# A change to a kernel

A Trainium2 kernel in raw Bass. Each change is traced through the code before it is run; then its result is given, and at the end why.

## The inputs

From the reference program:

~~~python
kernel_name = 'mk_sandwich_d1_jaxref_r8_dc7ed8'
~~~

The reference program's inputs, by name, type and shape:

~~~text
L0_attn_x: float32 [16, 256, 128]
L0_attn_Wq: float32 [8, 128, 16]
L0_attn_bq: float32 [8, 16]
L0_attn_Wk: float32 [8, 128, 16]
L0_attn_bk: float32 [8, 16]
L0_attn_Wv: float32 [8, 128, 16]
L0_attn_bv: float32 [8, 16]
L0_attn_Wc2q: float32 [8, 16, 8]
L0_attn_bc2q: float32 [8, 8]
L0_attn_Wo: float32 [128, 128]
L0_attn_bo: float32 [128]
L0_attn_g1: float32 [128]
L0_attn_beta1: float32 [128]
L0_attn_g2: float32 [128]
L0_attn_beta2: float32 [128]
L0_attn_W1: float32 [128, 512]
L0_attn_b1: float32 [512]
L0_attn_Wm: float32 [512, 8]
L0_attn_bm: float32 [8]
L0_attn_Wqo: float32 [8, 512]
L0_attn_bqo: float32 [512]
L0_attn_W2: float32 [512, 128]
L0_attn_b2: float32 [128]
L0_ffn_gate_w: float32 [128, 8]
L0_ffn_w1: float32 [8, 128, 512]
L0_ffn_b1: float32 [8, 512]
L0_ffn_w2: float32 [8, 512, 128]
L0_ffn_b2: float32 [8, 128]
~~~

## The kernel

This version passes the check below. Parts that the changes do not touch are left out, as marked.

~~~python
from contextlib import ExitStack
import concourse.bass as bass
from concourse import mybir
F32 = mybir.dt.float32
BF16 = mybir.dt.bfloat16
FP16 = mybir.dt.float16
I32 = mybir.dt.int32
ALU = mybir.AluOpType
ACT = mybir.ActivationFunctionType
AX_X = mybir.AxisListType.X
AX_XY = mybir.AxisListType.XY
RMAX = bass.bass_isa.ReduceOp.max
P = 128
PI = 3.141592653589793
LN_EPS = 1e-05
EPS_COS = 1e-08
MAGIC = 1.5 * 2.0 ** 23
# ... lines 18 to 25 left out
):
    NB, S, C = x_d.shape
    H, _, HD = Wq.shape
    NQ = Wc2q.shape[2]
    FF = W1.shape[1]
    NE, _, EF = ew1.shape
    assert C == P and H * HD == P and S == 2 * P and FF == 4 * P and EF == 4 * P
    TPB = S // P
    NT = NB * TPB
    GT = 4
    NG = NT // GT
    NH = 2
    GH = NG // NH
    TH = NT // NH
# ... lines 40 to 42 left out
    EC = EF // P
    HP = H // 2
    UW = 2 * TPB * S
    VW = HD + 1
    KC = 6 * HD
# ... lines 48 to 55 stand in the diff
        def sb(name, shape, dt=F32):
            return ctx.enter_context(nc.sbuf_tensor(name, shape, dt))
        def sem(name):
            return ctx.enter_context(nc.semaphore(name))
        ps = ctx.enter_context(nc.psum_tensor("ps", [P, 8, 512], F32))
# ... lines 61 to 66 left out
        u_sb = sb("u_sb", [P, NT, P])
        projf = proj[:, :]
        srow = projf[:, 0:NT * ROW].rearrange("p (t n) -> p t n", t=NT)
# ... lines 70 to 102 left out
        rt = arena[:, 0:6 * NT * NE].rearrange("p (a t e) -> p a t e", a=6, t=NT)
        q_off = [6 * NT * NE]
        def late(n):
            v = arena[:, q_off[0]:q_off[0] + n]
            q_off[0] += n
# ... lines 108 to 114 stand in the diff
        assert q_off[0] <= 13 * 512
        mv_all = sb("mv_all", [P, 2, NT])
        zrow = sb("zrow", [P, ROW])
# ... lines 118 to 120 left out
        late_s = sb("late_s", [P, 2496])
        qm = late_s[:, 0:8 * TH * NQ].rearrange("p (h k t n) -> p h k t n", h=NH, k=4, t=TH)
        tl = late_s[:, 1024:1024 + 20 * NT].rearrange("p (k t) -> p k t", k=20)
        ex = late_s[:, 1664:1664 + NT * NX].rearrange("p (t n) -> p t n", t=NT)
        lx = late_s[:, 1984:1984 + 2 * NT * NE].rearrange("p (k t e) -> p k t e", k=2, t=NT)
        wuv, b_row, b_perm = (late_s[:, 256 * i:256 * i + 256].rearrange("p (a n) -> p a n", a=2) for i in range(3))
        b_row, b_perm = b_row[0:1], b_perm[0:1]
        vb = sb("vb", [P, NT, H * VW + 16])
# ... lines 129 to 142 left out
        wm_sb = sb("wm_sb", [P, FC, NQ])
# ... lines 144 to 150 stand in the diff
        bA_bc = sb("bA_bc", [P, NQ])
# ... lines 152 to 155 left out
        be2c_bc = sb("be2c_bc", [P, C])
# ... lines 157 to 172 left out
        zsq = gb[:, 0, :, :]
        gw_sb = vecs[:, 0:NE]
# ... lines 175 to 185 stand in the diff
        mtok = sb("mtok", [P, 2, TPB, 2, H // 2], BF16)
# ... lines 187 to 193 left out
        qk_d = [nc.dram_tensor(f"qk_parts{i}", [6, P, S], BF16).ap() for i in range(2)]
        u_d = [nc.dram_tensor(f"u_parts{i}", [2, 2, P // 2, S], FP16).ap() for i in range(2)]
        m_d = [nc.dram_tensor(f"m_parts{i}", [2, H // 2, S], BF16).ap() for i in range(2)]
# ... lines 197 to 202 stand in the diff
            return bufs if shape is None else [v.rearrange("p (a n) -> p a n", a=shape) for v in bufs]
        xf = x_all[:, :, :].rearrange("p t c -> p (t c)")
        fw1 = cut_up(bigf, 0, EF, None, DEPTH)
        fw2 = cut_up(bigf, DEPTH * EF, EC * C, EC, DEPTH)
        frow = cut_up(xf, 0, RS * ROW, RS, DEPTH)
        a0 = 6 * NT * NE
        fg = cut_up(arena, a0, EC * TS, EC, 2)
        fxT = cut_up(arena, a0 + 2 * EC * TS, TS, None, 2)
        fxr = cut_up(xf, DEPTH * RS * ROW, RS * C, RS, 2)
# ... lines 212 to 218 stand in the diff
        fidx = sb("fidx", [P, DEPTH, RS], I32)
        fst = sb("fst", [P, 2, RS, 10])
# ... lines 221 to 244 left out
        dve_own = sem("dve_own")
# ... lines 246 to 266 left out
        h_done = sem("h_done")
# ... lines 268 to 275 stand in the diff
        f_rows = [sem(f"f_rows{i}") for i in range(DEPTH)]
        f_out = [sem(f"f_out{i}") for i in range(DEPTH)]
        fs = {n: sem("f_" + n) for n in (
            "bias xr xT_ps xT h_ps g y_ps yT y_tr wy st var r veps idx idxa nrm res").split()}
# ... lines 280 to 289 left out
        g_cos = gb[:, 0:2, :, :].rearrange("p a t n -> p (a t n)")
# ... lines 291 to 302 stand in the diff
            return not isinstance(i, int) or 0 <= DEPTH * i + j < NS
        def apart(eng):
            eng.sem_inc(stood, 1)
        block = ctx.enter_context(nc.Block())
        def T(k, h):
            return tl[:, k, h * TH:(h + 1) * TH]
        def rows(g, lo, hi):
            return srow[:, g * GT:(g + 1) * GT, lo:hi]
        def t_of(g):
            return u_sb[:, g * GT:(g + 1) * GT, :]
# ... lines 313 to 322 left out
        PARTS = [slice(0, 2 * GT), slice(2 * GT, NT)]
# ... lines 324 to 349 left out
        def _(sp):
# ... lines 351 to 399 left out
            def get_u(b):
                i = b % 2
                sp.wait_ge(u_put[i], 32 * (b // 2 + 1))
                if b >= 2:
                    sp.wait_ge(unit_ready, unit_no["cos", b - 2, HP - 1] + 1)
                q, k = (u_d[i][s].rearrange("j (n h) s -> (j n) h s", h=H) for s in range(2))
                for lo in (0, 16):
                    sp.dma_start(uqT[i][lo:lo + 16, :, :], q).then_inc(u_in[i], 16)
# ... lines 408 to 414 left out
                sp.dma_start(m_d[r].rearrange("a h s -> (a h) s"), mrow[:, r, :]).then_inc(m_put[r], 16)
# ... lines 416 to 424 stand in the diff
            put_qk(1)
# ... lines 426 to 433 left out
            def body(b, par, first, last, slow):
                put_max(b, 1)
# ... lines 436 to 442 stand in the diff
                if not last:
                    put_max(b + 1, 0)
                if b + 2 < NB:
                    get_qk(b + 2)
# ... lines 447 to 475 stand in the diff
            nc.gpsimd.memset(ident[:, :], 0.0).then_inc(consts_ready, 1)
# ... lines 477 to 479 left out
            for m in (ident, ident_b, ident_h):
                nc.gpsimd.affine_select(out=m[:, :], in_=m[:, :], compare_op=ALU.not_equal, fill=1.0, base=0,
                                        pattern=[[-1, P]], channel_multiplier=1).then_inc(consts_ready, 1)
            nc.gpsimd.memset(mhalf[:, :], -0.5).then_inc(consts_ready, 1)
            nc.gpsimd.memset(one[:, :], 1.0).then_inc(consts_ready, 1)
            nc.gpsimd.memset(vb[:, :, 0:H * VW].rearrange("p t (h n) -> p t h n", h=H)[:, :, :, HD:VW], 1.0).then_inc(consts_ready, 1)
            nc.gpsimd.memset(vb[:, :, H * VW:H * VW + 16], 1.0).then_inc(consts_ready, 1)
# ... lines 487 to 493 left out
            nc.gpsimd.memset(ones[:, :], 1.0).then_inc(consts_ready, 1)
# ... lines 495 to 497 left out
            nc.gpsimd.affine_select(out=tri[:, :], in_=ones[:, :], compare_op=ALU.is_gt, fill=0.0, base=0,
# ... lines 499 to 505 stand in the diff
            def pool_rstd(g):
                pool.wait_ge(st_var, g + 1)
                of_g = mv_all[:, 1, g * GT:(g + 1) * GT]
                nc.gpsimd.tensor_tensor(of_g, of_g, mhalf[:, 0:GT], ALU.pow).then_inc(st_rstd, 1)
            own_steps = [0]
            def chain(ins):
                own_steps[0] += 1
                ins.then_inc(pool_own, 1)
                pool.wait_ge(pool_own, own_steps[0])
            def split_qk(b):
                par = b % 2
                x, to = qk32[par], parts[par]
# ... lines 518 to 570 left out
            def body(b, par, first, last, slow):
                split_max(b, 1)
                if b + 2 < NB:
                    split_u(b + 2)
                    split_qk(b + 2)
                if not last:
                    split_max(b + 1, 0)
                xb = x_all[:, b * TPB:(b + 1) * TPB, :]
                nc.gpsimd.tensor_tensor(xb, xb, mv_all[:, 0, b * TPB:(b + 1) * TPB].unsqueeze(2).to_broadcast([P, TPB, C]), ALU.subtract)
            split_max(0, 0)
            batches(pool, body, False)
            pool.wait_ge(h_done, NB + 1)
# ... lines 583 to 589 stand in the diff
            def std_y(h):
                root(T(0, h), T(1, h), step["va"], step["ra"], h + 1)
# ... lines 592 to 631 stand in the diff
                par = j % 2
                pool.wait_ge(fs["var"], s + 1)
                apart(pool)
                nc.gpsimd.tensor_scalar(fst[:, par, :, 8], fst[:, par, :, 7], LN_EPS, None, ALU.add).then_inc(fs["veps"], 1)
                pool.wait_ge(fs["veps"], s + 1)
                nc.gpsimd.tensor_tensor(fst[:, par, :, 9], fst[:, par, :, 8], mhalf[:, 0:RS], ALU.pow).then_inc(fs["r"], 1)
            def f_store(i, j):
                s = DEPTH * i + j
                pool.wait_ge(fs["idx"], s + 1)
                pool.wait_ge(fs["res"], s + 1)
                apart(pool)
                for t in range(RS):
                    nc.gpsimd.indirect_dma_start(out2, bass.IndirectOffsetOnAxis(ap=fidx[:, j, t:t + 1], axis=0),
                                                 fres[j][:, t, :], None, bounds_check=NT * P - 1,
                                                 oob_is_err=False).then_inc(f_out[j], 16)
            def f_body(i, j):
                f_rstd(i, j)
                before = after(i, j, -1)
# ... lines 650 to 656 stand in the diff
                act.dma_start(wraw[:, i, :].rearrange("p (h d) -> p h d", h=H), w.rearrange("h c d -> c h d")).then_inc(qkv_loaded, 16)
# ... lines 658 to 773 left out
            def tanh(h):
                act.wait_ge(step["q8"], h + 1)
                nc.scalar.activation(qm[:, h, 2, :, :], qm[:, h, 0, :, :], ACT.Tanh).then_inc(step["tanh"], 1)
            def cos(h):
                act.wait_ge(step["ang"], h + 1)
                nc.scalar.activation(qm[:, h, 3, :, :], qm[:, h, 1, :, :], ACT.Sin, bias=halfpi[:, 0:1], scale=-2 * PI).then_inc(step["cos"], 1)
            def turn_qe(g):
                act.wait_ge(step["qe_ps"], g + 1)
                if g >= 2:
                    act.wait_ge(step["z_ps"], g - 1)
                nc.scalar.copy(qeT[g % 2], ps[:, g % 2, 0:P]).then_inc(step["qeT"], 1)
            def square_z(g):
                act.wait_ge(step["z_ps"], g + 1)
                if g:
                    act.wait_ge(step["zsq"], 2 * g)
                for i in range(GT):
                    t = g * GT + i
# ... lines 791 to 808 stand in the diff
                if g == NG - 1:
                    tanh(0)
# ... lines 811 to 819 left out
# ... lines 820 to 858 stand in the diff
                nc.scalar.copy(fxT[j % 2], ps[:, 0, 0:TS]).then_inc(fs["xT"], 1)
            def f_body(i, j):
                s = DEPTH * i + j
                par = j % 2
                for c in range(EC):
                    if c % 2 == 0:
                        act.wait_ge(fs["h_ps"], s * (EC // 2) + c // 2 + 1)
                    bias = fbias[:, s, c:c + 1] if isinstance(s, int) else fbias[:, bass.ds(s, 1), c:c + 1].rearrange("p s c -> p (s c)")
                    nc.scalar.activation(fg[par][:, c, :], ps[:, 1 + 2 * par + c // 2, (c % 2) * TS:(c % 2 + 1) * TS], ACT.Gelu,
                                         bias=bias).then_inc(fs["g"], 1)
# ... lines 869 to 873 left out
                bias = fbias[:, s, EC:EC + 1] if isinstance(s, int) else fbias[:, bass.ds(s, 1), EC:EC + 1].rearrange("p s c -> p (s c)")
# ... lines 875 to 883 left out
        def _(pe):
# ... lines 885 to 1148 left out
                nc.tensor.matmul(ps[:, 1, :], wo_c[:, :], aT[g % 2], start=True, stop=True).then_inc(step["y_ps"], 1)
# ... lines 1150 to 1162 left out
            def turn_qe(g):
# ... lines 1164 to 1166 left out
                flat = qe9[g // GH].rearrange("p t n -> p (t n)")
                c = (g % GH) * P
                nc.tensor.transpose(ps[:, g % 2, 0:P], flat[:, c:c + P], ident[:, :]).then_inc(step["qe_ps"], 1)
# ... lines 1170 to 1189 left out
            for h in range(NH):
                for g in range(GH * h, GH * (h + 1)):
                    if g % GH == 0:
                        turn_qe(g)
                        turn_qe(g + 1)
# ... lines 1195 to 1204 stand in the diff
                if exists(*after(i, j, -1)):
# ... lines 1206 to 1209 left out
            def f_up(i, j):
                s = DEPTH * i + j
                par = j % 2
                pe.wait_ge(f_w[j], 32 * (i + 1))
# ... lines 1214 to 1226 left out
            def f_back(i, j):
                s = DEPTH * i + j
                pe.wait_ge(fs["yT"], s + 1)
                if exists(*after(i, j, -1)):
                    pe.wait_ge(fs["wy"], s)
                for t in range(RS):
                    mm = nc.tensor.transpose(ps[:, 6, t * P:(t + 1) * P], fyT[j % 2][:, t * P:(t + 1) * P], ident[:, :])
                mm.then_inc(fs["y_tr"], 1)
# ... lines 1235 to 1242 left out
            f_in(0, 0)
# ... lines 1244 to 1250 stand in the diff
            def chain(ins):
                own_steps[0] += 1
                ins.then_inc(dve_own, 1)
                dve.wait_ge(dve_own, own_steps[0])
            dve.sem_inc(h_done, 1)
            nc.vector.memset(zrow[:, :], 0.0).then_inc(zfill, 1)
# ... lines 1257 to 1322 left out
            for i in range(2):
                last = nc.vector.tensor_tensor(u_row[:, i * w:(i + 1) * w], ps[0:1, 5, (2 + i) * w:(3 + i) * w], bc2q_row[:, :], ALU.add)
# ... lines 1325 to 1488 left out
                nc.vector.tensor_scalar(T(0, h).rearrange("p (g i) -> p g i", i=GT), turned(h, 32, 1)[:, :, :, 0], LN_EPS, None, ALU.add).then_inc(step["va"], 1)
# ... lines 1490 to 1494 left out
                nc.vector.tensor_tensor(q, q, bA_bc[:, :].unsqueeze(1).to_broadcast([P, TH, NQ]), ALU.add).then_inc(step["q8"], 1)
            def fold(h):
# ... lines 1497 to 1502 left out
                nc.vector.tensor_scalar(a, a, 0.5, None, ALU.min).then_inc(step["ang"], 1)
            def queries(h):
                dve.wait_ge(step["tanh"], h + 1)
                dve.wait_ge(step["cos"], h + 1)
                chain(nc.vector.tensor_tensor(qm[:, h, 2, :, :], qm[:, h, 2, :, :], qm[:, h, 3, :, :], ALU.mult))
                dve.wait_ge(step["sa"], h + 1)
                nc.vector.tensor_tensor(qe9[h][:, :, 0:NQ], qm[:, h, 2, :, :], over_q(qe9[h][:, :, NQ]), ALU.mult).then_inc(step["qe"], 1)
            def weigh(g):
                for p in range(2):
                    t = g * GT + 2 * p
                    dve.wait_ge(step["zsq"], 2 * g + p + 1)
# ... lines 1514 to 1536 stand in the diff
                chain(nc.vector.tensor_tensor(lw, gt, T(3, h).unsqueeze(2).to_broadcast([P, TH, NE]), ALU.mult))
                chain(nc.vector.tensor_tensor(lw, lw, bg_bc[:, 0:NE].unsqueeze(1).to_broadcast([P, TH, NE]), ALU.add))
# ... lines 1539 to 1565 stand in the diff
            first_sum(GH + 2)
# ... lines 1567 to 1570 left out
            var_y(1)
# ... lines 1572 to 1657 stand in the diff
                nc.vector.tensor_tensor(to[:, :, 0:EC], eb1_sb[:, e:e + 1, :].to_broadcast([P, NS, EC]),
                                        by.to_broadcast([P, NS, EC]), ALU.mult)
# ... lines 1660 to 1662 left out
            nc.vector.sem_inc(fs["bias"], 1)
# ... lines 1664 to 1687 left out
            def f_finish(i, j):
                s = DEPTH * i + j
                par = j % 2
                dve.wait_ge(fs["r"], s + 1)
                for t in range(RS):
                    nr = nc.vector.tensor_scalar(fwy[par][:, t, :], fwy[par][:, t, :], fst[:, par, t, 6:7], fst[:, par, t, 9:10],
                                                 ALU.subtract, ALU.mult)
                nr.then_inc(fs["nrm"], 1)
                dve.wait_ge(fs["nrm"], s + 1)
                for t in range(RS):
                    add = nc.vector.scalar_tensor_tensor(fres[j][:, t, :], frow[j][:, t, 0:C], frow[j][:, t, C + 3:C + 4], fwy[par][:, t, :],
                                                         ALU.add, ALU.add)
                add.then_inc(fs["res"], 1)
            def f_body(i, j):
                f_weigh(i, j)
# ... lines 1703 to 1709 stand in the diff
# ... lines 1710 to 1730 left out
~~~

## The check

Each version is built for the chip and then run in the instruction-level simulator with its race detector on. The run must end, and the outputs must be finite and agree with the reference within bounds. A version can fail by a data race, a semaphore race, a deadlock, NaN or inf, wrong values, a read of memory that it has not written, or a refusal by the build. The simulator fills memory that was never written with NaN and refuses most reads of bytes that still belong to an earlier tile.

## Change 1, to the kernel above

~~~diff
--- before.py
+++ after.py
@@ -48,8 +48,11 @@
     KU = 4 * NQ
     TS = 256
     RS = TS // P
-    NS = NT * P // TS + NE
-    ROW = C + 4
+    XS = (NT * P - NE) // TS
+    NS = XS + NE
+    RB = NT * P // TS + 1
+    NBLK = RB * NE // 2 + 1
+    ROW = C + 5
     assert UW == 1024 and H * NQ * 2 == P
     ctx = ExitStack()
     with ctx:
@@ -108,7 +111,6 @@
             return v
         aT = [late(GT * P) for i in range(2)]
         ysq = [late(GT * P) for i in range(2)]
-        tsq = [late(GT * P) for i in range(2)]
         qe9 = [late(TH * 32).rearrange("p (t n) -> p t n", t=TH) for i in range(NH)]
         qeT = [late(P) for i in range(2)]
         acc_s = late(GT * P)[0:64]
@@ -144,7 +146,7 @@
         b1c = sb("b1c", [P, FC])
         bm_row = sb("bm_row", [1, NQ])
         b2_row = sb("b2_row", [1, C])
-        xs_d = nc.dram_tensor("sorted_rows", [NS * TS, ROW], F32).ap()
+        xs_d = nc.dram_tensor("sorted_rows", [NBLK * TS, ROW], F32).ap()
         e9 = sb("e9", [1, P])
         one = sb("one", [1, P])
         wA = sb("wA", [P, NQ])
@@ -175,11 +177,19 @@
         tri = sb("tri", [P, P])
         ones = sb("ones", [P, P])
         pref = sb("pref", [P, NE])
-        tile_no = sb("tile_no", [P, NS])
+        side = sb("side", [P, NE])
+        row_from = sb("row_from", [P, NE])
+        blk_from = sb("blk_from", [P, NE])
+        expert_no = sb("expert_no", [P, NE])
+        extra_no = sb("extra_no", [P, XS])
+        diag = sb("diag", [P, NE, NE])
+        seg = sb("seg", [P, NE * TH])
+        seg_in = sb("seg_in", [P, NE, TH])
+        tri_m = sb("tri_m", [P, P])
         tok_id = sb("tok_id", [P, NT])
         rs = sb("rs", [P, 8, NT])
         sl_i = sb("sl_i", [P, NT], I32)
-        exp_i = sb("exp_i", [P, NS], I32)
+        exp_i = sb("exp_i", [P, 2, NS], I32)
         eb1_sb = sb("eb1_sb", [P, NE, EC])
         eb2_sb = sb("eb2_sb", [P, NE])
         mxs = sb("mxs", [P, 2, TPB, H])
@@ -197,6 +207,7 @@
         hsum = sb("hsum", [P, TPB, H])
         small = sb("small", [P, 8])
         flag = sb("flag", [P, 1], I32)
+        ZA = NBLK * RS // (2 * NB)
         DEPTH = 6
         def cut_up(flat, off, n, shape, depth):
             bufs = [flat[:, off + i * n:off + (i + 1) * n] for i in range(depth)]
@@ -212,7 +223,10 @@
         fyT = cut_up(arena, a0 + 2 * (EC + 1) * TS, TS, None, 2)
         fwy = cut_up(arena, a0 + 2 * (EC + 2) * TS, RS * C, RS, 2)
         fres = cut_up(arena, a0 + 2 * (EC + 3) * TS, RS * C, RS, DEPTH)
-        assert a0 + (2 * EC + 6 + DEPTH) * TS <= 13 * 512 and NS % DEPTH == 0
+        assert a0 + (2 * EC + 6 + DEPTH) * TS <= 13 * 512
+        ROUNDS = (NS + DEPTH - 1) // DEPTH
+        REST = NS - DEPTH * (ROUNDS - 1)
+        assert DEPTH <= NE and REST >= 4
         fbias = sb("fbias", [P, NS, EC + 1])
         fpart = sb("fpart", [P, NS, EC + 1])
         fidx_f = sb("fidx_f", [P, DEPTH, RS])
@@ -268,8 +282,8 @@
         zfill = sem("zfill")
         z_stored = sem("z_stored")
         step = {n: sem("c_" + n) for n in (
-            "zero at_ps aT y_ps y xg ysq p1 acc acT va ra qe q8 tanh ang cos sa qe_ps qeT z_ps zsq t tsq red "
-            "vb rb vc rc nm a1 ab x2c sqx redx vd rd xr ids").split()}
+            "zero at_ps aT y_ps y xg ysq p1 acc acT va ra qe q8 tanh ang cos sa qe_ps qeT z_ps zsq t tsq "
+            "vb rb vc rc s1 x2c sqx vd rd xr ids").split()}
         rsem = {n: sem("r_" + n) for n in "p e x i s".split()}
         scat = sem("scat")
         f_w = [sem(f"f_w{i}") for i in range(DEPTH)]
@@ -291,12 +305,12 @@
         def f_loop(eng, body):
             for j in range(DEPTH):
                 body(0, j)
-            with eng.Fori(1, NS // DEPTH - 1) as i:
+            with eng.Fori(1, ROUNDS - 1) as i:
                 i = eng.snap(i)
                 for j in range(DEPTH):
                     body(i, j)
-            for j in range(DEPTH):
-                body(NS // DEPTH - 1, j)
+            for j in range(REST):
+                body(ROUNDS - 1, j)
         def after(i, j, d):
             return i + (j + d) // DEPTH, (j + d) % DEPTH
         def exists(i, j):
@@ -416,9 +430,12 @@
             def get_max(b, r):
                 sp.wait_ge(m_put[r], 16 * (b + 1))
                 sp.dma_start(cqT[b % 3][KC:KC + 2, 4 * r:4 * r + 4, :], m_d[r]).then_inc(m_in[r], 16)
-            zv = xs_d.rearrange("(q p r) n -> q p r n", q=NB, p=P)
-            def zeros(i):
-                sp.dma_start(zv[i], zrow[:, :].unsqueeze(1).to_broadcast([P, NS * TS // P // NB, ROW])).then_inc(z_stored, 16)
+            zv = xs_d.rearrange("(p r) n -> p r n", p=P)
+            z_at = [0]
+            def zeros(n):
+                lo = z_at[0]
+                z_at[0] += n
+                sp.dma_start(zv[:, lo:lo + n, :], zrow[:, :].unsqueeze(1).to_broadcast([P, n, ROW])).then_inc(z_stored, 16)
             sp.wait_ge(zfill, 1)
             put_qk(0)
             get_qk(0)
@@ -436,7 +453,7 @@
                 if 2 <= b + 1 < NB:
                     get_u(b + 1)
                 get_max(b, 1)
-                zeros(b)
+                zeros(ZA)
                 if b + 2 < NB:
                     put_qk(b + 2)
                     put_u(b + 2)
@@ -447,29 +464,39 @@
                 if not last:
                     get_max(b + 1, 0)
             batches(sp, body, False)
+            left = NBLK * RS - z_at[0]
+            for i in range(4):
+                zeros(left * (i + 1) // 4 - left * i // 4)
+            sp.wait_ge(h_done, NB + 1)
+            def weights_in(j, e):
+                sp.dma_start(fw1[j], ew1[e].rearrange("e c f -> (e c) f")).then_inc(f_w[j], 16)
+                sp.dma_start(fw2[j], ew2[e].rearrange("e (c p) n -> p (e c) n", p=P)).then_inc(f_w[j], 16)
+            def rows_in(j, blk):
+                sp.dma_start(frow[j], xs_d.rearrange("(s t p) n -> s p t n", p=P, t=RS)[blk].rearrange(
+                    "s p t n -> p (s t) n")).then_inc(f_rows[j], 16)
+            for j in range(DEPTH):
+                weights_in(j, slice(j, j + 1))
+            sp.wait_ge(scat, 16 * NT)
+            for j in range(DEPTH):
+                blk = RB * (j // 2) + (RB - 1) * (j % 2)
+                rows_in(j, slice(blk, blk + 1))
             sp.wait_ge(rsem["x"], 1)
             def tile_in(i, j):
                 s = DEPTH * i + j
-                e = sp.value_load(exp_i[0:1, s:s + 1] if isinstance(s, int) else exp_i[0:1, bass.ds(s, 1)],
-                                  min_val=0, max_val=NE - 1)
-                if exists(i - 1, j):
-                    sp.wait_ge(fs["y_ps"], s - DEPTH + 1)
-                sp.dma_start(fw1[j], ew1[bass.ds(e, 1)].rearrange("e c f -> (e c) f")).then_inc(f_w[j], 16)
-                sp.dma_start(fw2[j], ew2[bass.ds(e, 1)].rearrange("e (c p) n -> p (e c) n", p=P)).then_inc(f_w[j], 16)
-                if exists(i - 1, j):
-                    sp.wait_ge(fs["res"], s - DEPTH + 1)
-                elif j == 0:
-                    sp.wait_ge(scat, 16 * NT)
-                sp.dma_start(frow[j], xs_d.rearrange("(s t p) n -> s p t n", p=P, t=RS)[bass.ds(s, 1)].rearrange(
-                    "s p t n -> p (s t) n")).then_inc(f_rows[j], 16)
-            for j in range(DEPTH):
-                tile_in(0, j)
-            with sp.Fori(1, NS // DEPTH) as i:
+                e, blk = (sp.value_load(exp_i[0:1, k, s:s + 1] if isinstance(s, int) else
+                                        exp_i[0:1, k, bass.ds(s, 1)], min_val=0, max_val=m) for k, m in ((0, NE - 1), (1, NBLK - 1)))
+                sp.wait_ge(fs["y_ps"], s - DEPTH + 1)
+                weights_in(j, bass.ds(e, 1))
+                sp.wait_ge(fs["res"], s - DEPTH + 1)
+                rows_in(j, bass.ds(blk, 1))
+            with sp.Fori(1, ROUNDS - 1) as i:
                 i = sp.snap(i)
                 for j in range(DEPTH):
                     tile_in(i, j)
+            for j in range(REST):
+                tile_in(ROUNDS - 1, j)
             for j in range(DEPTH):
-                sp.wait_ge(f_out[j], 16 * RS * NS // DEPTH)
+                sp.wait_ge(f_out[j], 16 * RS * (ROUNDS if j < REST else ROUNDS - 1))
         @block.gpsimd
         def _(pool):
             nc.gpsimd.memset(bdiag[:, :], 0.0).then_inc(zeros_ready, 1)
@@ -499,7 +526,7 @@
                                     pattern=[[1, P]], channel_multiplier=-1).then_inc(consts_ready, 1)
             nc.gpsimd.iota(pref[:, :], pattern=[[-1, NE]], base=NE, channel_multiplier=0,
                            allow_small_or_imprecise_dtypes=True).then_inc(consts_ready, 1)
-            nc.gpsimd.iota(tile_no[:, :], pattern=[[1, NS]], base=0, channel_multiplier=0,
+            nc.gpsimd.iota(extra_no[:, :], pattern=[[1, XS]], base=0, channel_multiplier=0,
                            allow_small_or_imprecise_dtypes=True).then_inc(consts_ready, 1)
             nc.gpsimd.iota(tok_id[:, :], pattern=[[S, NB], [1, TPB]], base=1, channel_multiplier=TPB,
                            allow_small_or_imprecise_dtypes=True).then_inc(consts_ready, 1)
@@ -583,7 +610,20 @@
             for h in range(NH):
                 nc.gpsimd.memset(qe9[h][:, :, :], 0.0).then_inc(step["zero"], 1)
             nc.gpsimd.tensor_copy(srow[:, :, C + 1], tok_id[:, :]).then_inc(step["ids"], 1)
-            nc.gpsimd.tensor_copy(srow[:, :, C + 3], mv_all[:, 0, :]).then_inc(step["ids"], 1)
+            for to, pattern, base in ((side, [[0, NE // 2], [-2, 2]], 1),
+                                      (row_from, [[RB * TS, NE // 2], [RB * TS - 1, 2]], 0),
+                                      (blk_from, [[RB, NE // 2], [RB - 1, 2]], 0),
+                                      (expert_no, [[1, NE]], 0)):
+                nc.gpsimd.iota(to[:, :], pattern=pattern, base=base, channel_multiplier=0,
+                               allow_small_or_imprecise_dtypes=True).then_inc(step["ids"], 1)
+            nc.gpsimd.iota(diag.rearrange("p a b -> p (a b)"), pattern=[[1, NE], [-1, NE]], base=0, channel_multiplier=0,
+                           allow_small_or_imprecise_dtypes=True).then_inc(step["ids"], 1)
+            nc.gpsimd.memset(seg[:, :], 1.0).then_inc(step["ids"], 1)
+            nc.gpsimd.memset(seg_in[:, :, :], 0.0).then_inc(step["ids"], 1)
+            nc.gpsimd.tensor_tensor(tri_m[:, :], tri[:, :], ones[:, :], ALU.subtract).then_inc(step["ids"], 1)
+            pool.wait_ge(step["ids"], 9)
+            nc.gpsimd.memset(seg.rearrange("p (e t) -> p e t", t=TH)[:, :, 0], 0.0).then_inc(step["ids"], 1)
+            nc.gpsimd.tensor_copy(seg_in[:, :, 0], row_from[:, :]).then_inc(step["ids"], 1)
             def root(src, dst, made, done, n):
                 pool.wait_ge(made, n)
                 nc.gpsimd.tensor_tensor(dst, src, mhalf[:, 0:TH], ALU.pow).then_inc(done, 1)
@@ -592,40 +632,24 @@
                 pool.wait_ge(step["ra"], h + 1)
                 pool.wait_ge(step["zero"], NH)
                 nc.gpsimd.tensor_tensor(qe9[h][:, :, NQ], T(0, h), T(1, h), ALU.mult).then_inc(step["sa"], 1)
-            def square_t(g):
-                pool.wait_ge(step["t"], 2 * g + 2)
-                if g >= 2:
-                    pool.wait_ge(step["red"], g - 1)
-                nc.gpsimd.tensor_tensor(tsq[g % 2].rearrange("p (t c) -> p t c", t=GT), t_of(g), t_of(g), ALU.mult).then_inc(step["tsq"], 1)
-            def add_shift(g):
-                pool.wait_ge(step["a1"], g + 1)
-                nc.gpsimd.tensor_tensor(t_of(g), t_of(g), be2c_bc[:, :].unsqueeze(1).to_broadcast([P, GT, C]), ALU.add).then_inc(step["ab"], 1)
             std_y(0)
             std_y(1)
-            for g in range(GH - 1):
-                square_t(g)
             root(T(2, 0), T(3, 0), step["vb"], step["rb"], 1)
-            square_t(GH - 1)
-            square_t(GH)
             root(T(4, 0), T(5, 0), step["vc"], step["rc"], 1)
-            add_shift(0)
-            square_t(GH + 1)
-            add_shift(1)
-            square_t(GH + 2)
-            add_shift(2)
             root(T(2, 1), T(3, 1), step["vb"], step["rb"], 2)
-            square_t(GH + 3)
-            add_shift(3)
             root(T(4, 1), T(5, 1), step["vc"], step["rc"], 2)
-            for h in range(NH):
-                root(T(6, h), T(7, h), step["vd"], step["rd"], h + 1)
-            pool.wait_ge(rsem["i"], 1)
-            pool.wait_ge(step["xr"], NH)
-            pool.wait_ge(step["ids"], 2)
-            pool.wait_ge(z_stored, 16 * NB)
-            for t in range(NT):
-                nc.gpsimd.indirect_dma_start(xs_d, bass.IndirectOffsetOnAxis(ap=sl_i[:, t:t + 1], axis=0),
-                                             srow[:, t, 0:ROW], None).then_inc(scat, 16)
+            root(T(6, 0), T(7, 0), step["vd"], step["rd"], 1)
+            def scatter(h, lo, hi):
+                pool.wait_ge(rsem["i"], h + 1)
+                pool.wait_ge(step["xr"], h + 1)
+                for t in range(h * TH + lo, h * TH + hi):
+                    nc.gpsimd.indirect_dma_start(xs_d, bass.IndirectOffsetOnAxis(ap=sl_i[:, t:t + 1], axis=0),
+                                                 srow[:, t, 0:ROW], None).then_inc(scat, 16)
+            pool.wait_ge(z_stored, 16 * (NB + 4))
+            scatter(0, 0, GT)
+            root(T(6, 1), T(7, 1), step["vd"], step["rd"], 2)
+            scatter(0, GT, TH)
+            scatter(1, 0, TH)
             out2 = out.rearrange("b s c -> (b s) c")
             def f_rstd(i, j):
                 s = DEPTH * i + j
@@ -650,7 +674,7 @@
                 if exists(*before):
                     f_store(*before)
             f_loop(pool, f_body)
-            f_store(NS // DEPTH - 1, DEPTH - 1)
+            f_store(ROUNDS - 1, REST - 1)
         @block.scalar
         def _(act):
             for i, w in enumerate((Wq, Wk, Wv)):
@@ -791,18 +815,26 @@
                     sq = nc.scalar.activation(zsq[:, i, :], zregion(g, i)[:, 0:C], ACT.Square, scale=C ** -0.5, accum_out=tl[:, 8, t:t + 1])
                     if i % 2:
                         sq.then_inc(step["zsq"], 1)
-            def scale_t(g):
-                act.wait_ge(step["nm"], g // GH + 1)
+            def square_t(g):
+                act.wait_ge(step["t"], 2 * g + 2)
+                if g:
+                    act.wait_ge(step["tsq"], g)
                 for i in range(GT):
                     t = g * GT + i
-                    a1 = nc.scalar.activation(t_of(g)[:, i, :], t_of(g)[:, i, :], ACT.Identity, bias=tl[:, 11, t:t + 1],
-                                              scale=tl[:, 3, t:t + 1])
-                a1.then_inc(step["a1"], 1)
+                    sq = nc.scalar.activation(ysq[0][:, i * P:(i + 1) * P], u_sb[:, t, :], ACT.Square, scale=C ** -0.5, accum_out=tl[:, 9, t:t + 1])
+                sq.then_inc(step["tsq"], 1)
             def square_x(g):
                 act.wait_ge(step["x2c"], g + 1)
-                if g >= 2:
-                    act.wait_ge(step["redx"], g - 1)
-                nc.scalar.activation(ysq[g % 2].rearrange("p (t c) -> p t c", t=GT), rows(g, 0, C), ACT.Square).then_inc(step["sqx"], 1)
+                if g:
+                    act.wait_ge(step["sqx"], g)
+                for i in range(GT):
+                    t = g * GT + i
+                    sq = nc.scalar.activation(ysq[1][:, i * P:(i + 1) * P], srow[:, t, 0:C], ACT.Square, scale=C ** -0.5, accum_out=tl[:, 17, t:t + 1])
+                sq.then_inc(step["sqx"], 1)
+            def exps(h):
+                act.wait_ge(rsem["e"], h + 1)
+                d = rt[:, 1, h * TH:(h + 1) * TH, :]
+                nc.scalar.activation(d, d, ACT.Exp).then_inc(rsem["s"], 1)
             turn(0)
             turn(1)
             for g in range(NG):
@@ -820,39 +852,42 @@
             square_z(0)
             turn_qe(2)
             square_z(1)
+            square_t(0)
             turn_qe(3)
-            square_z(2)
             cos(1)
             tanh(1)
+            square_z(2)
+            square_t(1)
             square_z(3)
+            square_t(2)
             turn_qe(4)
             turn_qe(5)
+            square_t(3)
             square_z(4)
-            scale_t(0)
             turn_qe(6)
             square_z(5)
+            square_t(4)
             turn_qe(7)
             square_z(6)
-            scale_t(1)
+            square_t(5)
             square_z(7)
-            scale_t(2)
-            scale_t(3)
+            square_t(6)
+            square_t(7)
             for g in range(GH):
                 square_x(g)
-            for g in range(GH, NG):
-                scale_t(g)
             nc.scalar.activation(hT[:, 0:1], mhalf[:, 0:1], ACT.Exp)
+            exps(0)
             for g in range(GH, NG):
                 square_x(g)
-            act.wait_ge(rsem["e"], 1)
-            nc.scalar.activation(rt[:, 1, :, :], rt[:, 1, :, :], ACT.Exp).then_inc(rsem["s"], 1)
+            exps(1)
             def f_xr(i, j):
                 s = DEPTH * i + j
                 act.wait_ge(f_rows[j], 16 * (i + 1))
                 if exists(*after(i, j, -2)):
                     act.wait_ge(fs["xT_ps"], s - 1)
                 for t in range(RS):
-                    xr = nc.scalar.activation(fxr[j % 2][:, t, :], frow[j][:, t, 0:C], ACT.Identity, scale=frow[j][:, t, C + 2:C + 3])
+                    xr = nc.scalar.activation(fxr[j % 2][:, t, :], frow[j][:, t, 0:C], ACT.Identity, bias=frow[j][:, t, C + 4:C + 5],
+                                              scale=frow[j][:, t, C + 2:C + 3])
                 xr.then_inc(fs["xr"], 1)
             def f_xT(i, j):
                 act.wait_ge(fs["xT_ps"], DEPTH * i + j + 1)
@@ -1195,10 +1230,11 @@
                     second_sum(g)
                     if g % GH and g + 1 < GH * (h + 1):
                         turn_qe(g + 1)
-            pe.wait_ge(rsem["p"], 1)
-            m = rt[:, 0, :, :].rearrange("p t e -> p (t e)")
-            nc.tensor.matmul(ps[:, 0, 0:NT * NE], tri[:, :], m, start=True, stop=True)
-            nc.tensor.matmul(ps[:, 1, 0:NT * NE], ones[:, :], m, start=True, stop=True).then_inc(rsem["p"], 1)
+            for h in range(NH):
+                pe.wait_ge(rsem["p"], 2 * h + 1)
+                m = rt[:, 0, h * TH:(h + 1) * TH, :].rearrange("p t e -> p (t e)")
+                nc.tensor.matmul(ps[:, 2 + h, 0:TH * NE], ones[:, :], m, start=True, stop=True)
+                nc.tensor.matmul(ps[:, 2 + h, TH * NE:2 * TH * NE], tri_m[:, :], m, start=True, stop=True).then_inc(rsem["p"], 1)
             def f_in(i, j):
                 s = DEPTH * i + j
                 pe.wait_ge(fs["xr"], s + 1)
@@ -1244,7 +1280,7 @@
             f_up(0, 0)
             f_in(0, 1)
             f_loop(pe, f_body)
-            f_back(NS // DEPTH - 1, DEPTH - 1)
+            f_back(ROUNDS - 1, REST - 1)
         @block.vector
         def _(dve):
             own_steps = [0]
@@ -1514,23 +1550,20 @@
                     z = zview(g, 0, ZW)[:, p]
                     nc.vector.tensor_tensor(u_sb[:, t:t + 2, :], z[:, :, 0:C], g2_bc.unsqueeze(1).to_broadcast([P, 2, C]), ALU.mult)
                     nc.vector.tensor_copy(ex[:, t:t + 2, :], z[:, :, C:ZW]).then_inc(step["t"], 1)
-            def sum_t(g):
-                dve.wait_ge(step["tsq"], g + 1)
-                nc.vector.tensor_reduce(tl[:, 9, g * GT:(g + 1) * GT], tsq[g % 2].rearrange("p (t c) -> p t c", t=GT), AX_X, ALU.add).then_inc(step["red"], 1)
             def var_z(h):
                 dve.wait_ge(step["zsq"], NG * (h + 1))
                 nc.vector.scalar_tensor_tensor(T(2, h), T(0, h), LN_EPS, T(8, h), ALU.mult, ALU.add).then_inc(step["vb"], 1)
             def var_o(h):
                 mt, st = (ex[:, h * TH:(h + 1) * TH, i] for i in range(2))
                 chain(nc.vector.tensor_tensor(T(12, h), mt, mt, ALU.mult))
-                dve.wait_ge(step["red"], GH * (h + 1))
-                chain(nc.vector.scalar_tensor_tensor(T(13, h), T(9, h), 1.0 / C, T(12, h), ALU.mult, ALU.subtract))
+                dve.wait_ge(step["tsq"], GH * (h + 1))
+                chain(nc.vector.tensor_tensor(T(13, h), T(9, h), T(12, h), ALU.subtract))
                 dve.wait_ge(step["rb"], h + 1)
-                nc.vector.scalar_tensor_tensor(T(11, h), T(3, h), -1.0, mt, ALU.mult, ALU.mult).then_inc(step["nm"], 1)
                 chain(nc.vector.tensor_tensor(T(14, h), T(13, h), T(3, h), ALU.mult))
                 chain(nc.vector.tensor_tensor(T(15, h), T(14, h), st, ALU.add))
                 chain(nc.vector.tensor_tensor(T(16, h), T(15, h), T(3, h), ALU.mult))
                 nc.vector.tensor_scalar(T(4, h), T(16, h), bg_bc[:, NE:NE + 1], None, ALU.add).then_inc(step["vc"], 1)
+                chain(nc.vector.tensor_tensor(T(11, h), T(3, h), mt, ALU.mult))
             def gate_o(h):
                 gt = ex[:, h * TH:(h + 1) * TH, 2:NX]
                 lw = lx[:, 1, h * TH:(h + 1) * TH, :]
@@ -1539,27 +1572,68 @@
             def logits(h):
                 lo, lw = lx[:, 0, h * TH:(h + 1) * TH, :], lx[:, 1, h * TH:(h + 1) * TH, :]
                 dve.wait_ge(step["rc"], h + 1)
+                chain(nc.vector.tensor_tensor(T(10, h), T(11, h), T(5, h), ALU.mult))
                 chain(nc.vector.tensor_tensor(lw, lw, T(5, h).unsqueeze(2).to_broadcast([P, TH, NE]), ALU.mult))
                 chain(nc.vector.tensor_tensor(lo, lo, lw, ALU.add))
             def add_shift(g):
-                dve.wait_ge(step["a1"], g + 1)
-                nc.vector.tensor_tensor(t_of(g), t_of(g), be2c_bc[:, :].unsqueeze(1).to_broadcast([P, GT, C]), ALU.add).then_inc(step["ab"], 1)
+                dve.wait_ge(step["rb"], g // GH + 1)
+                for i in range(GT):
+                    t = g * GT + i
+                    s1 = nc.vector.scalar_tensor_tensor(u_sb[:, t, :], u_sb[:, t, :], tl[:, 3, t:t + 1], be2c_bc[:, :], ALU.mult, ALU.add)
+                s1.then_inc(step["s1"], 1)
             def add_x(g):
-                dve.wait_ge(step["ab"], g + 1)
+                dve.wait_ge(step["s1"], g + 1)
                 dve.wait_ge(step["rc"], g // GH + 1)
                 for i in range(GT):
                     t = g * GT + i
                     x2 = nc.vector.scalar_tensor_tensor(srow[:, t, 0:C], u_sb[:, t, :], tl[:, 5, t:t + 1], x_all[:, t, :], ALU.mult, ALU.add)
                 x2.then_inc(step["x2c"], 1)
-            def sum_x(g):
-                dve.wait_ge(step["sqx"], g + 1)
-                nc.vector.tensor_reduce(tl[:, 17, g * GT:(g + 1) * GT], ysq[g % 2].rearrange("p (t c) -> p t c", t=GT), AX_X, ALU.add).then_inc(step["redx"], 1)
             def var_x(h):
-                dve.wait_ge(step["redx"], GH * (h + 1))
-                nc.vector.tensor_scalar(T(6, h), T(17, h), 1.0 / C, LN_EPS, ALU.mult, ALU.add).then_inc(step["vd"], 1)
-            def std_rows(h):
+                chain(nc.vector.tensor_tensor(T(12, h), T(10, h), T(10, h), ALU.mult))
+                dve.wait_ge(step["sqx"], GH * (h + 1))
+                nc.vector.scalar_tensor_tensor(T(6, h), T(17, h), LN_EPS, T(12, h), ALU.add, ALU.subtract).then_inc(step["vd"], 1)
+            def best(h):
+                lo, d, pick = lx[:, 0, h * TH:(h + 1) * TH, :], rt[:, 1, h * TH:(h + 1) * TH, :], rt[:, 2, h * TH:(h + 1) * TH, :]
+                top, first = (rs[:, i, h * TH:(h + 1) * TH] for i in range(2))
+                over_e = lambda v: v.unsqueeze(2).to_broadcast([P, TH, NE])
+                over_t = lambda v: v.unsqueeze(1).to_broadcast([P, TH, NE])
+                chain(nc.vector.tensor_reduce(top, lo, AX_X, ALU.max))
+                nc.vector.tensor_tensor(d, lo, over_e(top), ALU.subtract)
+                chain(nc.vector.tensor_tensor(pick, lo, over_e(top), ALU.is_equal))
+                chain(nc.vector.tensor_tensor(pick, pick, over_t(pref[:, :]), ALU.mult))
+                chain(nc.vector.tensor_reduce(first, pick, AX_X, ALU.max))
+                chain(nc.vector.tensor_tensor(pick, pick, over_e(first), ALU.is_equal))
+                nc.vector.tensor_tensor(rt[:, 0, h * TH:(h + 1) * TH, :], pick, over_t(side[:, :]), ALU.mult).then_inc(rsem["p"], 1)
+            def flat(k, h):
+                return rt[:, k, h * TH:(h + 1) * TH, :].rearrange("p t e -> p (t e)")
+            def last_row(h):
+                return flat(4, h).rearrange("p (e t) -> p e t", t=TH)[:, :, TH - 1]
+            def places(h):
+                pick = rt[:, 2, h * TH:(h + 1) * TH, :]
+                at = rt[:, 3, h * TH:(h + 1) * TH, :]
+                dve.wait_ge(step["ids"], 11)
+                dve.wait_ge(rsem["p"], 2 * h + 2)
+                chain(nc.vector.tensor_tensor(flat(3, h).rearrange("p (e t) -> p e t", t=TH),
+                                              ps[:, 2 + h, 0:TH * NE].rearrange("p (t e) -> p e t", e=NE), seg_in[:, :, :], ALU.add))
+                chain(nc.vector.tensor_tensor_scan(flat(4, h), seg[:, :], flat(3, h), 0.0, ALU.mult, ALU.add))
+                if h + 1 < NH:
+                    nc.vector.tensor_copy(seg_in[:, :, 0], last_row(h))
+                chain(nc.vector.tensor_tensor(at, flat(4, h).rearrange("p (e t) -> p t e", t=TH),
+                                              ps[:, 2 + h, TH * NE:2 * TH * NE].rearrange("p (t e) -> p t e", e=NE), ALU.add))
+                chain(nc.vector.tensor_tensor(at, at, pick, ALU.mult))
+                chain(nc.vector.tensor_reduce(rs[:, 6, h * TH:(h + 1) * TH], at, AX_X, ALU.add))
+                nc.vector.tensor_copy(sl_i[:, h * TH:(h + 1) * TH], rs[:, 6, h * TH:(h + 1) * TH]).then_inc(rsem["i"], 1)
+            def weight_in(h):
+                d = rt[:, 1, h * TH:(h + 1) * TH, :]
                 dve.wait_ge(step["rd"], h + 1)
-                nc.vector.tensor_copy(srow[:, h * TH:(h + 1) * TH, C + 2], T(7, h)).then_inc(step["xr"], 1)
+                nc.vector.tensor_tensor(d, d, T(7, h).unsqueeze(2).to_broadcast([P, TH, NE]), ALU.mult).then_inc(rsem["e"], 1)
+                nc.vector.tensor_copy(srow[:, h * TH:(h + 1) * TH, C + 2], T(7, h))
+                nc.vector.scalar_tensor_tensor(srow[:, h * TH:(h + 1) * TH, C + 4], T(7, h), -1.0, T(10, h), ALU.mult, ALU.mult)
+                nc.vector.tensor_tensor(srow[:, h * TH:(h + 1) * TH, C + 3], mv_all[:, 0, h * TH:(h + 1) * TH], T(10, h), ALU.subtract)
+            def weight_out(h):
+                dve.wait_ge(rsem["s"], h + 1)
+                chain(nc.vector.tensor_reduce(rs[:, 0, h * TH:(h + 1) * TH], rt[:, 1, h * TH:(h + 1) * TH, :], AX_X, ALU.add))
+                nc.vector.reciprocal(srow[:, h * TH:(h + 1) * TH, C], rs[:, 0, h * TH:(h + 1) * TH]).then_inc(step["xr"], 1)
             for g in range(GH + 2):
                 first_sum(g)
             var_y(0)
@@ -1572,86 +1646,77 @@
             weigh(0)
             angle(1)
             fold(1)
-            sum_t(0)
             weigh(1)
-            sum_t(1)
             weigh(2)
-            sum_t(2)
             queries(1)
             var_z(0)
             weigh(3)
-            sum_t(3)
             var_o(0)
+            gate_o(0)
             weigh(4)
-            gate_o(0)
-            sum_t(4)
+            add_shift(0)
             weigh(5)
-            sum_t(5)
+            add_shift(1)
+            weigh(6)
             logits(0)
             add_x(0)
-            weigh(6)
             add_x(1)
-            sum_t(6)
             var_z(1)
             weigh(7)
-            sum_t(7)
+            add_shift(2)
             add_x(2)
+            add_shift(3)
             add_x(3)
             var_o(1)
             gate_o(1)
-            for g in range(GH):
-                sum_x(g)
+            best(0)
             var_x(0)
-            for g in range(GH, NG):
-                add_shift(g)
+            add_shift(4)
+            add_shift(5)
+            places(0)
             logits(1)
-            for g in range(GH, NG):
-                add_x(g)
-            std_rows(0)
-            def over_e(v):
-                return v.unsqueeze(2).to_broadcast([P, NT, NE])
-            lo = lx[:, 0, :, :]
-            chain(nc.vector.tensor_reduce(rs[:, 0, :], lo, AX_X, ALU.max))
-            nc.vector.tensor_tensor(rt[:, 1, :, :], lo, over_e(rs[:, 0, :]), ALU.subtract)
-            chain(nc.vector.tensor_tensor(rt[:, 2, :, :], lo, over_e(rs[:, 0, :]), ALU.is_equal))
-            chain(nc.vector.tensor_tensor(rt[:, 2, :, :], rt[:, 2, :, :], pref[:, :].unsqueeze(1).to_broadcast([P, NT, NE]), ALU.mult))
-            chain(nc.vector.tensor_reduce(rs[:, 1, :], rt[:, 2, :, :], AX_X, ALU.max))
-            nc.vector.tensor_tensor(rt[:, 0, :, :], rt[:, 2, :, :], over_e(rs[:, 1, :]), ALU.is_equal).then_inc(rsem["p"], 1)
-            for g in range(GH, NG):
-                sum_x(g)
+            weight_in(0)
+            add_x(4)
+            weight_out(0)
+            add_x(5)
+            add_shift(6)
+            add_x(6)
+            add_shift(7)
+            add_x(7)
+            best(1)
             var_x(1)
-            dve.wait_ge(rsem["p"], 2)
-            chain(nc.vector.tensor_copy(rt[:, 3, :, :], ps[:, 1, 0:NT * NE].rearrange("p (t e) -> p t e", t=NT)))
-            for e in range(NE):
-                sc = nc.vector.tensor_tensor_scan(rt[:, 4, :, e], ones[:, 0:NT], rt[:, 3, :, e], 0.0, ALU.mult, ALU.add)
-            chain(sc)
-            cnt, til, end, beg = (rs[:, 2 + i, 0:NE] for i in range(4))
-            chain(nc.vector.tensor_scalar(cnt, rt[:, 4, NT - 1, :], 1.0 / TS, (TS - 1) / (2.0 * TS), ALU.mult, ALU.add))
-            chain(nc.vector.tensor_scalar(til, cnt, MAGIC, None, ALU.add))
-            chain(nc.vector.tensor_scalar(til, til, -MAGIC, None, ALU.add))
+            places(1)
+            weight_in(1)
+            weight_out(1)
+            cnt, til, end, beg, at = (rs[:, 2 + i, 0:NE] for i in range(5))
+            over_x = lambda v: v.unsqueeze(1).to_broadcast([P, XS, NE])
+            x_no = extra_no[:, :].unsqueeze(2).to_broadcast([P, XS, NE])
+            te = rt[:, 5, 0:NS, :]
+            low, high, to_x = rt[:, 0, 0:XS, :], rt[:, 1, 0:XS, :], rs[:, 7, 0:XS]
+            nc.vector.tensor_scalar(te[:, 0:NE, :], diag[:, :, :], 0.0, None, ALU.is_equal)
+            chain(nc.vector.tensor_tensor(cnt, last_row(NH - 1), row_from[:, :], ALU.subtract))
+            chain(nc.vector.tensor_tensor(cnt, cnt, side[:, :], ALU.mult))
+            chain(nc.vector.tensor_scalar(til, cnt, 1.0 / TS, (TS - 1) / (2.0 * TS), ALU.mult, ALU.add))
+            chain(nc.vector.tensor_scalar(til, til, MAGIC, None, ALU.add))
+            chain(nc.vector.tensor_scalar(til, til, -MAGIC - 1.0, 0.0, ALU.add, ALU.max))
             chain(nc.vector.tensor_tensor_scan(end, ones[:, 0:NE], til, 0.0, ALU.mult, ALU.add))
             chain(nc.vector.tensor_tensor(beg, end, til, ALU.subtract))
-            chain(nc.vector.tensor_tensor(rt[:, 4, :, :], rt[:, 4, :, :], rt[:, 3, :, :], ALU.subtract))
-            chain(nc.vector.tensor_tensor(rt[:, 4, :, :], rt[:, 4, :, :], ps[:, 0, 0:NT * NE].rearrange("p (t e) -> p t e", t=NT), ALU.add))
-            chain(nc.vector.scalar_tensor_tensor(rt[:, 4, :, :], beg.unsqueeze(1).to_broadcast([P, NT, NE]), float(TS), rt[:, 4, :, :],
-                                               ALU.mult, ALU.add))
-            chain(nc.vector.tensor_tensor(rt[:, 4, :, :], rt[:, 4, :, :], rt[:, 0, :, :], ALU.mult))
-            chain(nc.vector.tensor_reduce(rs[:, 6, :], rt[:, 4, :, :], AX_X, ALU.add))
-            std_rows(1)
-            nc.vector.tensor_tensor(rt[:, 1, :, :], rt[:, 1, :, :], over_e(tl[:, 7, :]), ALU.mult).then_inc(rsem["e"], 1)
-            te = rt[:, 5, 0:NS, :]
-            chain(nc.vector.tensor_tensor(te, tile_no[:, :].unsqueeze(2).to_broadcast([P, NS, NE]),
-                                        end.unsqueeze(1).to_broadcast([P, NS, NE]), ALU.is_ge))
-            chain(nc.vector.tensor_reduce(rs[:, 7, 0:NS], te, AX_X, ALU.add))
-            nc.vector.tensor_scalar(exp_i[:, :], rs[:, 7, 0:NS], NE - 1.0, None, ALU.min).then_inc(rsem["x"], 1)
-            dve.wait_ge(rsem["s"], 1)
-            chain(nc.vector.tensor_reduce(rs[:, 0, :], rt[:, 1, :, :], AX_X, ALU.add))
-            nc.vector.reciprocal(srow[:, :, C], rs[:, 0, :])
-            nc.vector.tensor_copy(sl_i[:, :], rs[:, 6, :]).then_inc(rsem["i"], 1)
-            chain(nc.vector.tensor_scalar(rs[:, 7, 0:NS], rs[:, 7, 0:NS], NE - 1.0, None, ALU.min))
-            chain(nc.vector.tensor_tensor(te, rs[:, 7, 0:NS].unsqueeze(2).to_broadcast([P, NS, NE]),
-                                        pref[:, :].unsqueeze(1).to_broadcast([P, NS, NE]), ALU.add))
-            chain(nc.vector.tensor_scalar(te, te, float(NE), None, ALU.is_equal))
+            nc.vector.tensor_tensor(low, x_no, over_x(beg), ALU.is_ge)
+            chain(nc.vector.tensor_tensor(high, x_no, over_x(end), ALU.is_ge))
+            chain(nc.vector.tensor_tensor(te[:, NE:NS, :], low, high, ALU.subtract))
+            chain(nc.vector.tensor_scalar(at, beg, -1.0, 1.0, ALU.mult, ALU.add))
+            chain(nc.vector.tensor_tensor(low, x_no, over_x(at), ALU.add))
+            chain(nc.vector.tensor_tensor(low, low, over_x(side[:, :]), ALU.mult))
+            chain(nc.vector.tensor_tensor(low, low, over_x(blk_from[:, :]), ALU.add))
+            chain(nc.vector.tensor_scalar(low, low, -(NBLK - 1.0), None, ALU.add))
+            chain(nc.vector.tensor_tensor(low, low, te[:, NE:NS, :], ALU.mult))
+            chain(nc.vector.tensor_reduce(to_x, low, AX_X, ALU.add))
+            nc.vector.tensor_scalar(exp_i[:, 1, NE:NS], to_x, NBLK - 1.0, None, ALU.add)
+            nc.vector.tensor_copy(exp_i[:, 1, 0:NE], blk_from[:, :])
+            nc.vector.tensor_copy(exp_i[:, 0, 0:NE], expert_no[:, :])
+            chain(nc.vector.tensor_tensor(high, te[:, NE:NS, :], over_x(expert_no[:, :]), ALU.mult))
+            chain(nc.vector.tensor_reduce(rs[:, 1, 0:XS], high, AX_X, ALU.add))
+            nc.vector.tensor_copy(exp_i[:, 0, NE:NS], rs[:, 1, 0:XS]).then_inc(rsem["x"], 1)
             for e in range(NE):
                 to = fpart if e else fbias
                 by = te[:, :, e:e + 1]
@@ -1703,7 +1768,7 @@
                 if exists(*after(i, j, -1)):
                     f_finish(*after(i, j, -1))
             f_loop(dve, f_body)
-            f_finish(NS // DEPTH - 1, DEPTH - 1)
+            f_finish(ROUNDS - 1, REST - 1)
 _INS = ['L0_attn_x', 'L0_attn_Wq', 'L0_attn_bq', 'L0_attn_Wk', 'L0_attn_bk', 'L0_attn_Wv', 'L0_attn_bv',
         'L0_attn_Wc2q', 'L0_attn_bc2q', 'L0_attn_Wo', 'L0_attn_bo', 'L0_attn_g1', 'L0_attn_beta1',
         'L0_attn_g2', 'L0_attn_beta2', 'L0_attn_W1', 'L0_attn_b1', 'L0_attn_Wm', 'L0_attn_bm',
~~~

### Trace

1. Hunks in order.
 - Constants: XS, NS, RB, NBLK, ROW. `tsq` is dropped from `arena`, and `xs_d` is resized.
 - New tiles: `side`, `row_from`, `blk_from`, `expert_no`, `extra_no`, `diag`, `seg`, `seg_in`, `tri_m`; `exp_i` becomes [P,2,NS].
 - ZA, ROUNDS and REST; semaphores lose `red nm a1 ab redx xr`-era names (`xr` itself stays) and gain `s1`.
 - `f_loop` gets a short last round.
 - SP: `zeros(n)`, early `weights_in`/`rows_in`, new `tile_in`, new `f_out` totals.
 - Pool: constants under `ids`, squares and shifts removed, `scatter` in halves.
 - ACT: `square_t`, `square_x` with `accum_out`, `exps(h)`, a bias in `f_xr`.
 - PE: routing matmuls per half in banks 2 and 3.
 - DVE: mean correction, `best`, `places`, `weight_in`, `weight_out`, the tile table.

2. Numbers. `weigh(7)` is the last group, so NG=8, GH=4, NT=32, TH=16, NB=16. `late_s` fits NE=8, NX=10. Then XS=4088//256=15, NS=23, RB=17, NBLK=69, ROW=133, ROUNDS=4, REST=5, ZA=4. `te` takes 23 of 32 rows and `low` 15. The f-buffers end at 1536+20·256=6656=13·512, so the assert holds. `srow` now needs 4256 columns of `proj`, whose shape is left out. The new tiles add about 2 KB per partition; the total cannot be formed.

3. Are all of `xs_d`'s rows zeroed before the scatter? Each partition owns 138 rows. Sixteen calls of 4 give 64, and `left`=74 is cut into 18, 19, 18, 19. There are 20 DMAs, and Pool waits `z_stored` ≥ 16·20, the full total. This assumes that `batches` calls the body once per batch; its lines are left out.

4. Do two experts of a pair collide? `row_from` is 4352a and 4352a+4351, `side` +1 and −1. At most 4096 tokens need at most 17 blocks when both counts round up, and RB is 17. Extra tiles number at most the sum of floor((n−1)/256), hence 15=XS. An empty expert gets its own unused end block. Unused extras give `to_x`=0 and block 68, which only zeros reach. The early `rows_in` blocks 0,16,17,33,34,50 equal `blk_from`.

5. `places`. m is pick·side; `ones` gives tile totals, and `seg_in` puts `row_from` at t=0 of each segment. `seg` is 0 at t=0, so the scan restarts per expert and is inclusive. `tri_m`=tri−ones contributes the exclusive prefix minus the total, so `at` is the exact slot for both directions. For h=1, `seg_in` gets `last_row(0)`; a later chained DVE instruction completes before its next read. Each add has one PSUM input, which the Trainium skill's PSUM page allows.

6. Is `side` or `tri_m` read before Pool makes it? `best(0)` precedes DVE's `ids` wait of 11. Pool issues nine `ids` increments: one copy, four iotas, `diag`, `seg`, `seg_in`, `tri_m`. It waits for 9 before any `root`. DVE has already waited on `sa` and `rb`, which follow that wait, and PE gets `rsem["p"]` from DVE. Ordered. `seg` and `seg_in` need counts 10 and 11, covered by `wait_ge(step["ids"], 11)`.

7. Can `rsem["p"]` be met by the wrong increment? `best(0)` makes 1, PE makes 2, `places(0)` waits 2, only then `best(1)` makes 3, and PE makes 4. Banks 2 and 3 were last read by DVE's `angle(0)` and `angle(1)`, which precede `best(0)`. The two `start=True` matmuls share a bank but accumulate nothing over each other. Later FFN writes to these banks need scattered rows, hence finished `places`.

8. Does `add_shift` overwrite `u_sb` while ACT squares it? Groups 0–3 follow `var_o(0)`, which waits `tsq` ≥ 4; groups 4–7 follow `var_o(1)`, which waits 8. `add_x` waits `s1`. The `ysq` slots' older readers finish before `var_y(1)`, which precedes `weigh(0)`.

9. Deadlock between ACT and DVE? ACT's `cos(1)`, before `square_z(2)`, needs `fold(1)`, which sits after `weigh(0)` and before `weigh(2)`. `square_t(2)` needs `weigh(2)`, fed by `square_z(2)`. `turn_qe(4)` needs `queries(1)`, directly after `weigh(2)`. `square_t(3)` needs `weigh(3)`; `var_z(0)` before it needs `zsq` 8, given by `square_z(3)`. `var_o(1)` needs `square_t(7)`, after `weigh(7)`. `var_x(0)` needs `square_x(0..3)`, fed by `add_x(3)`. `exps(0)` needs `weight_in(0)`, before `add_x(4)`. Pool's `root(T(6,0))` precedes the first scatter. No cycle.

10. Arithmetic. `square_t` scales by C^-0.5, so T9 is a mean of squares and T13=T9−T12 is right. The row held is the true one plus T10=r·mean·T5. `var_x` subtracts T10², valid where the true row has zero mean, as the old formula without mean subtraction also required. `f_xr` adds −T7·T10, and column C+3 holds mean−T10. These undo the offset.

11. Tile table. `til` is rounded, then −MAGIC−1 (an exact fp32 number) and max 0 give the extra tiles. `low` = (x−beg+1)·side+blk_from matches the second and later blocks. `low` overwrites rt[0] only after `p`=4; `high` overwrites the first half of rt[1] after ACT's Exp and `weight_out`. The last copy increments `x`, with the other writes of `exp_i` before it.

12. Scatter and loads. `scatter(h)` waits for `i` and `xr`. The `xr` increment follows all of half h's `srow` writes in DVE's queue, through a chain wait, and C+1 is covered by Pool's wait of 9. `rows_in` writes `x_all` only after all 32 scatters; scatter of half 1 follows `add_x(7)`. `f_out` totals: j<5 has four rounds, j=5 three, and `f_store(3, 4)` closes the tail. Prefetch from i=2, j=5 reaches tile (3,2), which exists.

13. Early weights. `weights_in` writes `bigf` after `h_done` NB+1, during the phase that used to precede it. Does `bigf` hold anything read later, or `hT`, which ACT still writes with its dummy Exp? The layout of both is left out. No printed access contradicts it, and `h_done` is also the point from which Pool reuses `arena`.

14. `diag.rearrange` and `seg.rearrange` act on the tensor itself; `tensor.rearrange` is a described form. Two `value_load`s per tile raise SP's register use, with no limit printed.

15. Weighing. Every printed ordering and index closes. The riskiest new access is the early DMA into `bigf`, closed as far as shown by `sp.wait_ge(h_done, NB + 1)`; next come `proj`'s unseen width and the builder forms. The forecast is a pass with those reservations.

Verdict before the run: it passes the check (chance of passing: 68 in 100).

### Result

The version failed with a data race.

~~~text
RaceCondition: Single-core race (core 0)
READ(late_s) without proper synchronization with prior op WRITE(late_s) which is DVE instruction #461, but this READ is only synchronized with DVE instructions through #457.
Prior Instruction I-10481 : DVE TensorCopy out=[dt.float32@late_s_set+1784:[[2496, 128], [1, 20]]] in=[dt.float32@ps_set+3200:[[4096, 128], [138, 2], [1, 10]]]  update:S[c_t]++1
Current Instruction I-10485 : DVE TensorTensor out=[dt.float32@late_s_set+1408:[[2496, 128], [1, 16]]] in=[dt.float32@late_s_set+1664:[[2496, 128], [10, 16]], dt.float32@late_s_set+1664:[[2496, 128], [10, 16]]] op=AluOpType.mult  update:S[dve_own]++1
~~~

## Trying a fix

The write is `weigh(3)`'s first copy into `ex`: offset 1784 is 1664 + 12·10, hence t = 12. The read is `var_o(0)`'s `mt·mt` into `T(12, 0)`, at 1408. Counting back from #461 over a product, `var_z(0)` and the `qe` product makes #457 the chained product of `queries(1)`, the last DVE work then waited for. The second copy, t = 14, is equally open. Formerly `sum_t(3)` waited for `tsq`, whose Pool square waited for `t`; the change dropped `sum_t`, and its `tsq` wait in `var_o` stands one instruction too late. The repair must put that count before the read: `square_t(3)` waits `t` ≥ 8, all of `weigh(3)`. Moving the existing wait also covers `var_o(1)`. The other printed new DVE reads follow a chain or a semaphore wait.

~~~diff
--- before.py
+++ after.py
@@ -1556,6 +1556,6 @@
             def var_o(h):
                 mt, st = (ex[:, h * TH:(h + 1) * TH, i] for i in range(2))
+                dve.wait_ge(step["tsq"], GH * (h + 1))
                 chain(nc.vector.tensor_tensor(T(12, h), mt, mt, ALU.mult))
-                dve.wait_ge(step["tsq"], GH * (h + 1))
                 chain(nc.vector.tensor_tensor(T(13, h), T(9, h), T(12, h), ALU.subtract))
                 dve.wait_ge(step["rb"], h + 1)
~~~

With the wait in front, `tsq` at 4 or 8 implies that both copies of `weigh(3)` or `weigh(7)` have finished before `ex` is read. The same wait already stood one instruction later, and ACT's square needs nothing from the moved product, so no deadlock is added, nor any space or count. What remains is a later fault that this one hid, above all the early DMA into `bigf` and the unseen constants' ordering. Chance of passing: 73 in 100.

The patched version passed the check.

The pass confirms that the moved wait orders `weigh(3)`'s copies before the product; the patched version was not run on a chip. It is a cure: ACT's squares waited for `t`, so the order is real, with no instruction or count added. The product of `mt` now also waits for those squares. The early loads and routing stay as changed. `var_o(1)` was already ordered by `add_x(3)`'s `s1` wait.

## Why change 1 failed

The rule is in the message and in the Trainium skill's VectorE page: queue order does not make a same-engine read-after-write safe. In the passing kernel `sum_t(3)` ran between `weigh(3)` and `var_o(0)`, and its `tsq` wait reached back to the copies. One intervening instruction removed the measured staleness, which likely spares t = 12 and 13. The copy for t = 14 and 15 directly precedes the read, so a chip is exposed there; not run.

The trace in hindsight. No step tested the DVE pair `ex` written, `mt` read. Step 8 came nearest: "Groups 0–3 follow `var_o(0)`, which waits `tsq` ≥ 4". That is true of what follows `var_o(0)`, but it looks only at `u_sb` and passes over the first instruction of `var_o`, which stood before that wait. Step 9 followed `var_o` for deadlock only, step 10 for arithmetic only. Step 15 is false where it says "Every printed ordering and index closes": this pair is printed and was not ordered.

The diff shows it: it removes the call of `sum_t(3)` and leaves `weigh(3)` and `var_o(0)` next to each other. The second half is different: `add_x(3)` waits `s1` ≥ 4, raised by a DVE instruction after `weigh(7)`, before `var_o(1)` reads. The deciding orderings in steps 7 and 9 hold, and the run of the patched version showed no second fault.

To carry over. When a change removes or moves a wait for another engine, check whether that wait also ordered an engine's earlier writes before a later read by the same engine, including reads placed above the next remaining wait.
